# A change to a kernel

A Trainium2 kernel in raw Bass. Each change is traced through the code before it is run; then its result is given, and at the end why.

## The inputs

From the reference program:

~~~python
kernel_name = 'mk_adj_preln_d2_adj_r2_31dd20'
~~~

The reference program's inputs, by name, type and shape:

~~~text
x: float32 [5120, 64]
adj: float32 [5120, 5120]
L0_gnn_W_u: float32 [64, 64]
L0_gnn_diag_u: float32 [2048]
L0_gnn_par_u: float32 [2]
L0_gnn_W_i: float32 [64, 64]
L0_gnn_diag_i: float32 [3072]
L0_gnn_par_i: float32 [2]
L0_gnn_ln_gamma: float32 [64]
L0_gnn_ln_beta: float32 [64]
L1_gnn_weight: float32 [4, 64, 64]
L1_gnn_bias: float32 [64]
~~~

## The kernel

This version passes the check below. Parts that the changes do not touch are left out, as marked.

~~~python
import concourse.bass as bass
from concourse import mybir
from contextlib import ExitStack
F32 = mybir.dt.float32
F32R = mybir.dt.float32r
ALU = mybir.AluOpType
ACT = mybir.ActivationFunctionType
P = 128
N = 5120
D = 64
NT = N // P
NU = 2048
RB = 512
NB = N // RB
TB = RB // P
CW = 256
CR = 1024
CA = N // CR
NJ = N // CW
SA = CA * 4
OCT = 8
NO = NT // OCT
EPS = 1e-5
NR = 4
UA = NT // 2
Q_T = 16
Q_NEXT = 17
HEAD = 4
PAIRS = NB // 2
S_B = NJ * SA
S_C = S_B + NB * NB * 4
S_D = S_C + NB * (NB + 1) // 2 * 4
S_END = S_D + NB * (NB + 1) // 2 * 4
def pieces_beside(q):
    first = SA - Q_NEXT
    if q < Q_T:
        share = UA - first
        return [(1, first + n) for n in range(q * share // Q_T, (q + 1) * share // Q_T)]
    return [(2, q - Q_NEXT)] if q >= Q_NEXT else []
def build(nc, x, adj, W_u, diag_u, par_u, W_i, diag_i, par_i, gamma, beta, weight, bias, out):
    ctx = ExitStack()
    with ctx:
        def sb(name, shape, dt=F32):
            return ctx.enter_context(nc.sbuf_tensor(name, shape, dt))
        def pb(name, shape):
            return ctx.enter_context(nc.psum_tensor(name, shape, F32))
        def sem(name):
            return ctx.enter_context(nc.semaphore(name))
        nat = sb("nat", [P, NB, 2048])
        rowwise = ExitStack()
        hT = rowwise.enter_context(nc.sbuf_tensor("hT", [D, 2, OCT * P], F32))
        tmp = rowwise.enter_context(nc.sbuf_tensor("tmp", [P, OCT, D], F32))
        T0 = rowwise.enter_context(nc.sbuf_tensor("T0", [P, 2, OCT, D], F32))
        stats = rowwise.enter_context(nc.sbuf_tensor("stats", [P, 2, 2, OCT, 6], F32))
        w_ui = rowwise.enter_context(nc.sbuf_tensor("w_ui", [D, 2, D], F32))
        dg_row = rowwise.enter_context(nc.sbuf_tensor("dg_row", [NT, P], F32))
# ... lines 57 to 60 left out
        e_hl = phase_a.enter_context(nc.sbuf_tensor("e_hl", [P, NT, P], F32R))
        n_hi = phase_a.enter_context(nc.sbuf_tensor("n_hi", [P, NR, 2 * CW], F32R))
        n_lo = phase_a.enter_context(nc.sbuf_tensor("n_lo", [P, NR, 2 * CW], F32R))
        tS = phase_a.enter_context(nc.sbuf_tensor("tS", [P, CW], F32))
# ... lines 65 to 71 left out
        r_B = sb("r_B", [P, 3 * D])
# ... lines 73 to 89 left out
        hacc = early.enter_context(nc.sbuf_tensor("hacc", [P, N], F32))
        evec = early.enter_context(nc.sbuf_tensor("evec", [P, NT, D], F32))
        h0 = early.enter_context(nc.sbuf_tensor("h0", [P, NT, D], F32))
# ... lines 93 to 99 left out
        loaded = [sem(f"loaded{s}") for s in range(NB)]
# ... lines 101 to 119 left out
        acc_copied, fin_ready, fin_a, fin_v, rows_hi, rows_ready, uw_ready, t2_ready, t2_copied = (sem(n) for n in (
            "acc_copied", "fin_ready", "fin_a", "fin_v", "rows_hi", "rows_ready", "uw_ready", "t2_ready",
            "t2_copied"))
        out_ready, out_sent = sem("out_ready"), sem("out_sent")
        def f32(ap):
            return ap.bitcast(F32)
        fin4 = fin[:, :].rearrange("p (m c) -> p m c", m=TB)
        t_rows = fin[:, RB:RB + 2 * D].rearrange("p (j d) -> p j d", j=2)
        pd_row = fin[:, RB:RB + NT]
        def turned(o):
            return (acc if o % 2 == 0 else psT)[0:D, 0:2, :]
        out_v = out.rearrange("(t p) d -> p t d", p=P)
        x_v = x.rearrange("(t p) d -> p t d", p=P)
        def used_before_d(slot):
            return 2 * NB + 1 + min(NB - HEAD, slot + 1)
        block = ctx.enter_context(nc.Block())
        @block.sync
        def _(sp):
            for o in range(NO):
                tiles = slice(o * OCT, (o + 1) * OCT)
                sp.dma_start(xin[:, tiles, :], x_v[:, tiles, :]).then_inc(x_in[o], 16)
            sp.dma_start(w_ui[:, 0, :], W_u).then_inc(w_in, 16)
# ... lines 142 to 146 left out
            def slot_left(slot, uses):
                if not isinstance(uses, int):
                    sp.lower_val(uses)
                sp.wait_ge(w_in, 64)
                sp.wait_ge(slot_used[slot], uses)
            def load_a(slot, c, col, uses=None):
                dst = nat[:, slot, :].rearrange("p (m n) -> p m n", n=CW)
                src = adj_a[c, :, :, bass.ds(col, CW)]
                if uses is not None:
                    slot_left(slot, uses)
                sp.dma_start(dst, src).then_inc(loaded[slot], 16)
            def load_b(j, row, uses, slot=None):
                slot = j if slot is None else slot
                dst = nat[:, slot, :].rearrange("p (m n) -> p m n", n=RB)
                src = adj[bass.ds(row, RB), j * RB:(j + 1) * RB].rearrange("(m p) n -> p m n", p=P)
                slot_left(slot, uses)
                sp.dma_start(dst, src).then_inc(loaded[slot], 16)
            for slot in range(NB):
                load_a(slot, slot % CA, slot // CA * CW)
            with sp.Fori(1, NJ // 2) as it:
                for slot in range(NB):
                    load_a(slot, slot % CA, it * (2 * CW) + slot // CA * CW, it)
            with sp.Fori(0, NB) as r:
                for j in reversed(range(NB)):
                    load_b(j, r * RB, r + NB)
            slot = NB
            for r in range(HEAD):
                for j in reversed(range(NB - 1 - r, NB)):
                    slot -= 1
                    load_b(j, (NB - 1 - r) * RB, 2 * NB, slot)
            with sp.Fori(HEAD, NB) as r:
                row = (NB - 1) * RB - r * RB
                for j in reversed(range(NB)):
                    if j >= NB - 1 - HEAD:
                        load_b(j, row, r + (2 * NB + 1 - HEAD))
                    else:
                        with sp.If(r > NB - 2 - j):
                            load_b(j, row, r + (NB + 2 + j))
                        sp.end_ifs()
            with sp.Fori(0, PAIRS) as m:
                for j in range(NB):
                    if j <= PAIRS:
                        load_b(j, (NB - 1) * RB - m * RB, m + used_before_d(NB - 1 - j), NB - 1 - j)
                    else:
                        with sp.If(m < NB - j):
                            load_b(j, (NB - 1) * RB - m * RB, m + used_before_d(NB - 1 - j), NB - 1 - j)
                        sp.end_ifs()
                for j in range(PAIRS):
                    if j == 0:
                        load_b(j, m * RB, m + (used_before_d(j) + 1), j)
                    else:
                        with sp.If(m > j - 1):
                            load_b(j, m * RB, m + (used_before_d(j) + 1), j)
                        sp.end_ifs()
        @block.gpsimd
        def _(pool):
            nc.gpsimd.memset(ident[:, :], 0.0).then_inc(pchain, 1)
            nc.gpsimd.memset(eps[:, :], EPS).then_inc(const_ready, 1)
            pool.wait_ge(pchain, 1)
            nc.gpsimd.affine_select(out=ident[:, :], in_=ident[:, :], compare_op=ALU.not_equal, fill=1.0, base=0,
                                    pattern=[[-1, P]], channel_multiplier=1).then_inc(const_ready, 1)
            nc.gpsimd.memset(hacc[:, 0:N // 2], 0.0).then_inc(acc_free, 1)
            nc.gpsimd.memset(hacc[:, N // 2:N], 0.0).then_inc(acc_free, 1)
            nc.gpsimd.memset(r_B[:, :], 0.0).then_inc(pchain, 1)
            nc.gpsimd.memset(r_C[:, :], 0.0).then_inc(pchain, 1)
            pool.wait_ge(const_ready, 2)
            pool.wait_ge(pchain, 3)
            pool.wait_ge(w_in, 64)
            for h in (slice(0, D), slice(D, P)):
                nc.gpsimd.tensor_copy(r_sum[h, :], ident[h, h]).then_inc(consts, 1)
            nc.gpsimd.tensor_copy(r_B[0:D, 0:D], ident[0:D, 0:D]).then_inc(consts, 1)
            nc.gpsimd.tensor_copy(r_B[D:P, 2 * D:3 * D], ident[D:P, D:P]).then_inc(consts, 1)
            nc.gpsimd.tensor_copy(r_C[D:P, 0:D], ident[D:P, D:P]).then_inc(consts, 1)
            nc.gpsimd.tensor_tensor(r_B[0:D, D:2 * D], wk[0:D, 1, :], wk[0:D, 3, :], ALU.subtract).then_inc(consts, 1)
            nc.gpsimd.tensor_tensor(w_0[:, :], wk[0:D, 0, :], wk[0:D, 2, :], ALU.subtract).then_inc(consts, 1)
            nc.gpsimd.tensor_tensor(r_B[D:P, D:2 * D], wk[D:P, 2, :], wk[D:P, 2, :], ALU.add).then_inc(consts, 1)
            nc.gpsimd.tensor_tensor(r_C[D:P, D:2 * D], wk[D:P, 2, :], wk[D:P, 2, :], ALU.add).then_inc(consts, 1)
            nc.gpsimd.tensor_tensor(r_C[0:D, D:2 * D], wk[0:D, 3, :], wk[0:D, 3, :], ALU.add).then_inc(consts, 1)
            pool.wait_ge(consts, 10)
            nc.gpsimd.tensor_tensor(r_D[:, :], wk[:, 3, :], wk[:, 3, :], ALU.add).then_inc(consts, 1)
            def n_low(u, slot, m):
                pool.wait_ge(n_hi_ready, u + 1)
                nc.gpsimd.tensor_tensor(n_lo[:, m, :].unsqueeze(1), nat[:, slot, m * 2 * CW:(m + 1) * 2 * CW],
                                        f32(n_hi[:, m, :]).unsqueeze(1), ALU.subtract).then_inc(n_lo_ready, 1)
# ... lines 231 to 255 left out
            with pool.Fori(0, NB) as r:
                pool.wait_ge(rows_ready, r + 1)
                rows = bass.ds(r * TB, TB)
                nc.gpsimd.tensor_copy(uw_hi[:, rows, D:P], f32(vw_hi[:, rows, D:P])).then_inc(uw_ready, 1)
                nc.gpsimd.tensor_copy(uw_lo[:, rows, D:P], f32(vw_lo[:, rows, D:P])).then_inc(uw_ready, 1)
            with pool.Fori(0, NB) as r:
                pool.wait_ge(rows_ready, r + NB + 1)
                rows = bass.ds((NB - 1) * TB - r * TB, TB)
                nc.gpsimd.tensor_copy(vw_hi[:, rows, 0:D], f32(uw_hi[:, rows, 0:D])).then_inc(t2_copied, 1)
                nc.gpsimd.tensor_copy(vw_hi[:, rows, D:P], f32(uw_lo[:, rows, 0:D])).then_inc(t2_copied, 1)
            with pool.Fori(0, PAIRS) as m:
                for b, row in ((0, m * -1 + (NB - 1)), (1, m)):
                    pool.wait_ge(out_ready, m * 2 + (b + 1))
                    pool.dma_start(out[bass.ds(row * RB, RB), :].rearrange("(m p) d -> p m d", p=P),
                                   outacc[:, bass.ds(row * TB, TB), :]).then_inc(out_sent, 16)
            pool.wait_ge(out_sent, 16 * NB)
        @block.scalar
        def _(act):
# ... lines 274 to 279 left out
            def hi_strip(s, k):
                act.wait_ge(transposed, s + 1)
                act.wait_ge(strip_used, s - 3)
                nc.scalar.activation(hi[:, k, :], psT[:, k, :], ACT.Copy).then_inc(hi_ready, 1)
            def n_high(u, slot, m, level=None, wait=True):
                if level is not None:
                    act.wait_ge(loaded[slot], level)
                if wait:
                    act.wait_ge(n_used, u - (NR - 1))
                nc.scalar.activation(n_hi[:, m, :], nat[:, slot, m * 2 * CW:(m + 1) * 2 * CW],
                                     ACT.Copy).then_inc(n_hi_ready, 1)
            def t_copy(j):
                act.wait_ge(t_ready, j)
                nc.scalar.activation(tS[:, :], fin[:, 0:CW], ACT.Copy).then_inc(t_copied, 1)
            def t_high(j, b):
                act.wait_ge(t_row, j)
                nc.scalar.activation(tT[:, b, :, 0:D], t_rows[:, :, :], ACT.Copy).then_inc(t_hi, 1)
            act.wait_ge(const_ready, 2)
            for step in range(NO + 4):
# ... lines 299 to 303 left out
                if 0 <= o < NO:
                    act.wait_ge(rs1, o + 1)
                    for m in range(OCT):
                        last = nc.scalar.activation(h0[:, o * OCT + m, :], xin[:, o * OCT + m, :], ACT.Relu,
                                                    bias=nmr[:, 0, o % 2, m:m + 1], scale=rs[:, 0, o % 2, m:m + 1])
                    last.then_inc(h0_ready, 1)
                o = step - 4
                if 0 <= o < NO:
                    tiles = slice(o * OCT, (o + 1) * OCT)
                    act.wait_ge(e_ready, o + 1)
                    nc.scalar.activation(e_hl[:, tiles, 0:D], evec[:, tiles, :], ACT.Copy).then_inc(e_hi, 1)
                c = 0 if step == 2 else step - 3 if step > 3 else CA
                if c < CA:
                    for m in range(NR):
                        n_high(c * NR + m, c, m, 16 if m == 0 else None, wait=c > 0)
            for k in range(4):
                act.wait_ge(transposed, k + 1)
                nc.scalar.activation(hi[:, k, :], psT[:, k, :], ACT.Copy).then_inc(hi_ready, 1)
            for u in range(SA - Q_NEXT):
                n_high(UA + u, CA, u, 16 if u == 0 else None)
            t_copy(1)
            t_high(1, 0)
            for q in (0, 1):
                for _, u in pieces_beside(q):
                    n_high(UA + u, CA + u // NR, u % NR, 16 if u % NR == 0 else None)
            def block_a(j, b, level, after, ahead=True, final=False):
                for q in range(16 if final else SA):
                    if q == Q_T and not final:
                        t_copy(j + 2)
                    if q == Q_NEXT + 1 and not final:
# ... lines 334 to 346 left out
            for step in range(NO + 5):
# ... lines 348 to 379 left out
                if 0 <= o < NO:
# ... lines 381 to 383 left out
                    nc.scalar.activation(hT[:, 0, :], turned(0).rearrange("p a b -> p (a b)"),
                                         ACT.Copy).then_inc(T0_tc, 1)
            def copy_acc(strips, bank, row):
                act.wait_ge(strip_used, strips)
                if row is not None:
                    act.wait_ge(fin_ready, row)
                nc.scalar.activation(accS[:, :], acc[:, bank, :], ACT.Copy).then_inc(acc_copied, 1)
            def event_b(row):
                rows = bass.ds(row * TB, TB)
                act.wait_ge(fin_ready, row + 1)
                nc.scalar.activation(vw_hi[:, rows, D:P], fin4[:, :, 0:D], ACT.Copy).then_inc(rows_hi, 1)
                nc.scalar.activation(part[:, rows, :], fin4[:, :, 2 * D:3 * D], ACT.Copy).then_inc(fin_a, 1)
            def event_c(r):
                rows = bass.ds((NB - 1) * TB - r * TB, TB)
                act.wait_ge(t2_ready, r + 1)
                nc.scalar.activation(uw_hi[:, rows, 0:D], t2[:, :, :], ACT.Copy).then_inc(rows_hi, 1)
            def row_of_strips(base, chunks, bank, done, event=None, urgent=False):
                copy_acc(base, bank, done)
                if event is not None and urgent:
                    event()
                for k in range(4):
                    hi_strip(base + (4 + k), k)
                    if k == 1 and event is not None and not urgent:
                        event()
                if not isinstance(chunks, int) or chunks > 1:
                    with act.Fori(1, chunks) as c:
                        for k in range(4):
                            hi_strip(base + c * 4 + (4 + k), k)
            for k in range(4):
                hi_strip(S_B + k, k)
            with act.Fori(0, NB) as c:
                for k in range(4):
                    hi_strip(c * 4 + (S_B + 4 + k), k)
            row_of_strips(S_B + 4 * NB, NB, 0, None, lambda: event_b(0))
            with act.Fori(1, PAIRS) as q:
                for b in (0, 1):
                    base = act.snap(q * (8 * NB) + (S_B + 4 * NB * b))
                    row_of_strips(base, NB, 1 - b, q * 2 + (b - 1), lambda: event_b(q * 2 + (b - 1)))
            row_of_strips(S_C, 1, 1, NB - 1, lambda: event_b(NB - 1), urgent=True)
            act.wait_ge(uw_zeroed, 2)
            for r in range(1, HEAD):
                row_of_strips(S_C + 2 * r * (r + 1), r + 1, 1 - r % 2, NB + r - 1, lambda: event_c(r - 1), urgent=r == 1)
            with act.Fori(HEAD // 2, PAIRS) as q:
                for b in (0, 1):
                    r = q * 2 + b
                    base = act.snap(r * (r + 1) * 2 + S_C)
                    row_of_strips(base, r + 1, 1 - b, r + (NB - 1), lambda: event_c(r - 1))
            row_of_strips(S_D, NB, 1, 2 * NB - 1, lambda: event_c(NB - 1), urgent=True)
            row_of_strips(S_D + 4 * NB, 1, 0, 2 * NB)
            with act.Fori(1, PAIRS - 1) as m:
                base = act.snap(m * (4 * (NB + 1)) + S_D)
                row_of_strips(base, NB - m, 1, m * 2 + (2 * NB - 1))
                base = act.snap(m * (4 * NB) + (S_D + 4 * NB))
                row_of_strips(base, m + 1, 0, m * 2 + 2 * NB)
            end = S_END - 4 * (NB + 1)
            row_of_strips(end, PAIRS + 1, 1, 3 * NB - 3)
            row_of_strips(S_END - 4 * PAIRS, PAIRS - 1, 0, 3 * NB - 2)
            copy_acc(S_END, 1, 3 * NB - 1)
        @block.vector
        def _(dve):
            link_at = [0]
            def link(ins):
                link_at[0] += 1
                ins.then_inc(dchain, 1)
                dve.wait_ge(dchain, link_at[0])
            def statistics(src, which, b, done):
                for m in range(OCT):
                    last = nc.vector.bn_stats(stats[:, which, b, m, :], src(m))
                link(last)
                for m in range(OCT):
                    last = nc.vector.bn_aggr(mv[:, which, b, m, :], stats[:, which, b, m, :])
                last.then_inc(done, 1)
            def scales(which, b, done):
                link(nc.vector.reciprocal(rs[:, which, b, :], std[:, which, b, :]))
                nc.vector.scalar_tensor_tensor(out=nmr[:, which, b, :], in0=mv[:, which, b, :, 0], scalar=-1.0,
                                               in1=rs[:, which, b, :], op0=ALU.mult, op1=ALU.mult).then_inc(done, 1)
# ... lines 460 to 503 left out
            def lo_strip(s, k):
                dve.wait_ge(hi_ready, s + 1)
                nc.vector.tensor_tensor(lo[:, k, :], psT[:, k, :], f32(hi[:, k, :]), ALU.subtract).then_inc(lo_ready, 1)
            def t_low(j, b):
                dve.wait_ge(t_hi, j)
                nc.vector.tensor_tensor(tT[:, b, :, D:P], t_rows[:, :, :], f32(tT[:, b, :, 0:D]),
                                        ALU.subtract).then_inc(t_split, 1)
            def add_group(j, g, b):
                dve.wait_ge(acc_free, j * 10 + 2)
                dve.wait_ge(strip_used, j * SA + g * 2 + 2)
                rows = bass.ds(g * RB, RB)
                nc.vector.tensor_tensor(hacc[:, rows], acc[:, b, :], hacc[:, rows], ALU.add).then_inc(acc_free, 1)
# ... lines 516 to 581 left out
            dve.wait_ge(T0_out, NO)
            def event_b(row):
                rows = bass.ds(row * TB, TB)
                dve.wait_ge(fin_a, row + 1)
                nc.vector.tensor_tensor(vw_lo[:, rows, D:P], fin4[:, :, 0:D], f32(vw_hi[:, rows, D:P]),
                                        ALU.subtract).then_inc(rows_ready, 1)
                nc.vector.tensor_tensor(outacc[:, rows, :], fin4[:, :, D:2 * D], outacc[:, rows, :],
                                        ALU.add).then_inc(fin_v, 1)
            def event_c(r):
                rows = bass.ds((NB - 1) * TB - r * TB, TB)
                dve.wait_ge(fin_ready, r + (NB + 1))
                dve.wait_ge(fin_a, NB)
                dve.wait_ge(rows_ready, r + NB)
                nc.vector.tensor_tensor(t2[:, :, :], fin4[:, :, 0:D], part[:, rows, :], ALU.add).then_inc(dchain, 1)
                dve.wait_ge(dchain, r * 2 + (link_at[0] + 1))
                nc.vector.scalar_tensor_tensor(out=t2[:, :, :], in0=t2[:, :, :], scalar=2.0,
                                               in1=f32(vw_hi[:, rows, 0:D]),
                                               op0=ALU.mult, op1=ALU.subtract).then_inc(dchain, 1)
                dve.wait_ge(dchain, r * 2 + (link_at[0] + 2))
                nc.vector.tensor_tensor(t2[:, :, :], t2[:, :, :], f32(vw_lo[:, rows, 0:D]),
                                        ALU.subtract).then_inc(t2_ready, 1)
                nc.vector.tensor_tensor(outacc[:, rows, :], fin4[:, :, D:2 * D], outacc[:, rows, :],
                                        ALU.add).then_inc(fin_v, 1)
                dve.wait_ge(rows_hi, r + (NB + 1))
                nc.vector.tensor_tensor(uw_lo[:, rows, 0:D], t2[:, :, :], f32(uw_hi[:, rows, 0:D]),
                                        ALU.subtract).then_inc(rows_ready, 1)
            def event_d(r, n):
                rows = bass.ds(r * TB, TB)
                dve.wait_ge(fin_ready, n + (2 * NB + 1))
                nc.vector.tensor_tensor(outacc[:, rows, :], fin4[:, :, 0:D], outacc[:, rows, :],
                                        ALU.add).then_inc(out_ready, 1)
            def row_of_strips(base, chunks, event, urgent=False):
                if urgent:
                    event()
                for k in range(4):
                    lo_strip(base + (4 + k), k)
                    if k == 1 and not urgent:
                        event()
                if not isinstance(chunks, int) or chunks > 1:
                    with dve.Fori(1, chunks) as c:
                        for k in range(4):
                            lo_strip(base + c * 4 + (4 + k), k)
            for k in range(4):
                lo_strip(S_B + k, k)
            with dve.Fori(0, NB) as c:
                for k in range(4):
                    lo_strip(c * 4 + (S_B + 4 + k), k)
            with dve.Fori(1, NB) as r:
                row_of_strips(dve.snap(r * (4 * NB) + S_B), NB, lambda: event_b(r - 1))
            row_of_strips(S_C, 1, lambda: event_b(NB - 1), urgent=True)
            dve.wait_ge(fin_v, NB)
            row_of_strips(S_C + 4, 2, lambda: event_c(0), urgent=True)
            with dve.Fori(2, NB) as r:
                row_of_strips(dve.snap(r * (r + 1) * 2 + S_C), r + 1, lambda: event_c(r - 1))
            row_of_strips(S_D, NB, lambda: event_c(NB - 1), urgent=True)
            dve.wait_ge(fin_v, 2 * NB)
            row_of_strips(S_D + 4 * NB, 1, lambda: event_d(NB - 1, 0))
            with dve.Fori(1, PAIRS - 1) as m:
                row_of_strips(dve.snap(m * (4 * (NB + 1)) + S_D), NB - m, lambda: event_d(m - 1, m * 2 - 1))
                row_of_strips(dve.snap(m * (4 * NB) + (S_D + 4 * NB)), m + 1, lambda: event_d(m * -1 + (NB - 1), m * 2))
            row_of_strips(S_END - 4 * (NB + 1), PAIRS + 1, lambda: event_d(PAIRS - 2, NB - 3))
            row_of_strips(S_END - 4 * PAIRS, PAIRS - 1, lambda: event_d(PAIRS, NB - 2))
            event_d(PAIRS - 1, NB - 1)
        @block.tensor
        def _(pe):
            mm = nc.tensor.matmul
            pe.wait_ge(const_ready, 2)
            def turn(src, o, done):
                for m in range(OCT):
                    last = nc.tensor.transpose(turned(o)[:, m // 4, m % 4 * P:(m % 4 + 1) * P], src[:, m, :],
                                               ident[:, :])
                last.then_inc(done, 1)
            def times(w, o, dst, done):
                for m in range(OCT):
                    last = mm(dst[:, m * D:(m + 1) * D], hT[:, o % 2, m * P:(m + 1) * P], w, start=True, stop=True)
                last.then_inc(done, 1)
# ... lines 658 to 694 left out
            def t_finish(j):
                pe.wait_ge(t_copied, j)
                for i in range(2):
                    last = mm(t_rows[:, i, :], tS[:, i * P:(i + 1) * P], r_sum[:, :], start=True, stop=True)
                last.then_inc(t_row, 1)
            def transpose_a(slot, k):
                for m in range(4):
                    at = ((k // 2) * 4 + m) * CW + (k % 2) * P
                    last = nc.tensor.transpose(psT[:, k, m * P:(m + 1) * P], nat[:, slot, at:at + P], ident[:, :])
                last.then_inc(transposed, 1)
            def block_a(j, b, last_block=False, ahead_two=True):
                slot0, next0 = b * CA, (1 - b) * CA
                for q in range(SA):
# ... lines 708 to 719 left out
                    if ahead and k == 3:
                        first.then_inc(slot_used[next_slot], 1)
                    mm(acc[:, bank, :], tT[:, b, tile, :], lo[:, k, :], start=False, stop=tile == 1).then_inc(strip_used, 1)
                    if not last_block:
# ... lines 724 to 740 left out
            for step in range(NO + 4):
# ... lines 742 to 750 left out
                if 0 <= o < NO:
# ... lines 752 to 758 left out
                    times(w_0[:, :], 0, fin[:, o % 2 * RB:(o % 2 + 1) * RB], T0_w)
            def transpose_b(slot, k, level=None):
                if level is not None:
                    pe.wait_ge(loaded[slot], level)
                for m in range(TB):
                    at = m * RB + k * P
                    last = nc.tensor.transpose(psT[:, k, m * P:(m + 1) * P], nat[:, slot, at:at + P], ident[:, :])
                last.then_inc(transposed, 1)
            def products(phase, j, k, bank, start, stop, leaves=None):
# ... lines 768 to 779 left out
                last.then_inc(strip_used, 1)
            def finish(row, rhs):
                pe.wait_ge(acc_copied, row + 1)
                for m in range(TB):
                    last = mm(fin4[:, m, 0:rhs.shape[1]], accS[:, m * P:(m + 1) * P], rhs[:, :], start=True, stop=True)
                last.then_inc(fin_ready, 1)
            def chunk(phase, j, bank, strip, ahead, level, first=False, last=False, close=None, urgent=False,
                      prior=None):
                def t(k):
                    if ahead is not None:
                        pe.wait_ge(lo_ready, strip + (k + 1))
                        transpose_b(ahead, k, level if k == 0 else None)
                def p(k):
                    if ahead is None:
                        pe.wait_ge(lo_ready, strip + (k + 1))
                    leaves = None
                    if k == 3 and ahead is not None:
                        leaves = slot_used[ahead]
                    if k == 0 and prior is not None:
                        leaves = slot_used[prior]
                    products(phase, j, k, bank, first and k == 0, last and k == 3, leaves)
                t(0)
                if close is not None and urgent:
                    t(1)
                    close()
                    p(0)
                else:
                    p(0)
                    t(1)
                p(1)
                if close is not None and not urgent:
                    close()
                for k in (2, 3):
                    t(k)
                    p(k)
            def level_b(r):
                return r * 16 + 16 * (NB + 1)
# ... lines 817 to 820 left out
            for k in range(4):
                transpose_b(NB - 1, k, level_b(0) if k == 0 else None)
            def row_b(r, b, base, **head):
                chunk("B", NB - 1, b, base, NB - 2, level_b(r), first=True, **head)
                for j in reversed(range(1, NB - 1)):
                    if j == NB - 3 + b and "close" in head:
                        pe.wait_ge(rows_ready, r)
                        pe.wait_ge(fin_v, r)
                    chunk("B", j, b, base + 4 * (NB - 1 - j), j - 1, level_b(r))
                chunk("B", 0, b, base + 4 * (NB - 1), NB - 1, level_b(r + 1), last=True)
            row_b(0, 0, S_B, prior=NB - 1)
            row_b(1, 1, S_B + 4 * NB, close=lambda: finish(0, r_B))
            with pe.Fori(1, PAIRS) as q:
                for b in (0, 1):
                    row_b(q * 2 + b, b, pe.snap(q * (8 * NB) + (S_B + 4 * NB * b)),
                          close=lambda: finish(q * 2 + (b - 1), r_B))
            def close_last_b():
                finish(NB - 1, r_B)
                pe.wait_ge(uw_ready, 2 * NB)
            def close_c(r):
                pe.wait_ge(fin_v, r + (NB - 1))
                pe.wait_ge(fin_a, NB)
                finish(r + (NB - 1), r_C)
            def close_first_c():
                close_c(1)
                pe.wait_ge(rows_ready, NB + 1)
            strip, slot = S_C, NB - 1
            for r in range(HEAD):
                for j in reversed(range(NB - 1 - r, NB)):
                    slot -= 1
                    ahead, level = (slot, 16 * (2 * NB + 1)) if slot >= 0 else (NB - 1, 16 * (2 * NB + 2))
                    head = {}
                    if j == NB - 1:
                        head = dict(close=[close_last_b, close_first_c, lambda: close_c(2), lambda: close_c(3)][r],
                                    urgent=r < 2)
                    elif j > NB - 1 - r:
                        pe.wait_ge(rows_ready, 2 * NB - j)
                    chunk("C", j, r % 2, strip, ahead, level, first=j == NB - 1, last=j == NB - 1 - r, **head)
                    strip += 4
            def level_c(j, r):
                return r * 16 + 16 * (2 * NB + 2 - HEAD + min(0, j - (NB - 1 - HEAD)))
            with pe.Fori(HEAD // 2, PAIRS) as q:
                for b in (0, 1):
                    r = q * 2 + b
                    base = pe.snap(r * (r + 1) * 2 + S_C)
                    def more(j, **head):
                        if j < NB - 1:
                            pe.wait_ge(rows_ready, 2 * NB - j)
                        chunk("C", j, b, base + 4 * (NB - 1 - j), j - 1, level_c(j - 1, r), first=j == NB - 1, **head)
                    def diagonal(j):
                        chunk("C", j, b, base + 4 * (NB - 1 - j), NB - 1, level_c(NB - 1, r + 1), last=True)
                    more(NB - 1, close=lambda: close_c(r))
                    for j in reversed(range(NB - HEAD - b, NB - 1)):
                        more(j)
                    for n in range(HEAD // 2, PAIRS):
                        j = NB - 1 - 2 * n - b
                        with pe.If(q == n):
                            diagonal(j)
                        pe.end_ifs()
                        if n < PAIRS - 1:
                            with pe.If(q > n):
                                more(j)
                                more(j - 1)
                            pe.end_ifs()
            def level_d(slot, m):
                return m * 16 + 16 * (used_before_d(slot) + 1)
            def close_last_c():
                pe.wait_ge(fin_v, 2 * NB - 1)
                finish(2 * NB - 1, r_C)
                pe.wait_ge(t2_copied, 2 * NB)
            def close_d(n):
                if isinstance(n, int) and n == 0:
                    pe.wait_ge(fin_v, 2 * NB)
                else:
                    pe.wait_ge(out_ready, n)
                finish(n + 2 * NB, r_D)
            def long_row(m, base, **head):
                def more(j, **head):
                    chunk("D", j, 0, base + 4 * j, NB - 2 - j, level_d(NB - 2 - j, m), first=j == 0, **head)
                def diagonal(j):
                    chunk("D", j, 0, base + 4 * j, 0, level_d(0, m + 1), last=True)
                more(0, **head)
                if isinstance(m, int):
                    for j in range(1, NB - 1 - m):
                        more(j)
                    diagonal(NB - 1 - m)
                    return
                for j in range(1, PAIRS + 1):
                    more(j)
                for j in range(PAIRS + 1, NB - 1):
                    with pe.If(m == NB - 1 - j):
                        diagonal(j)
                    pe.end_ifs()
                    if j < NB - 2:
                        with pe.If(m < NB - 1 - j):
                            more(j)
                        pe.end_ifs()
            def short_row(m, base, head):
                def more(j, **head):
                    chunk("D", j, 1, base + 4 * j, j + 1, level_d(j + 1, m) + 16, first=j == 0, **head)
                def diagonal(j, **head):
                    end = isinstance(m, int) and m == PAIRS - 1
                    chunk("D", j, 1, base + 4 * j, None if end else NB - 1, None if end else level_d(NB - 1, m + 1),
                          last=True, **head)
                if isinstance(m, int):
                    if m == 0:
                        diagonal(0, first=True, **head)
                        return
                    more(0, **head)
                    for j in range(1, m):
                        more(j)
                    diagonal(m)
                    return
                more(0, **head)
                for j in range(1, PAIRS - 1):
                    with pe.If(m == j):
                        diagonal(j)
                    pe.end_ifs()
                    if j < PAIRS - 2:
                        with pe.If(m > j):
                            more(j)
                        pe.end_ifs()
            long_row(0, S_D, close=close_last_c, urgent=True)
            short_row(0, S_D + 4 * NB, dict(close=lambda: close_d(0)))
            with pe.Fori(1, PAIRS - 1) as m:
                long_row(m, pe.snap(m * (4 * (NB + 1)) + S_D), close=lambda: close_d(m * 2 - 1))
                short_row(m, pe.snap(m * (4 * NB) + (S_D + 4 * NB)), dict(close=lambda: close_d(m * 2)))
            long_row(PAIRS - 1, S_END - 4 * (NB + 1), close=lambda: close_d(NB - 3))
            short_row(PAIRS - 1, S_END - 4 * PAIRS, dict(close=lambda: close_d(NB - 2)))
            pe.wait_ge(out_ready, NB - 1)
            finish(3 * NB - 1, r_D)
_NAMES = ["x", "adj", "L0_gnn_W_u", "L0_gnn_diag_u", "L0_gnn_par_u", "L0_gnn_W_i", "L0_gnn_diag_i", "L0_gnn_par_i",
          "L0_gnn_ln_gamma", "L0_gnn_ln_beta", "L1_gnn_weight", "L1_gnn_bias"]
def kernel(**inputs):
    import numpy as np
# ... lines 956 to 960 left out
    for name in _NAMES:
        a = np.ascontiguousarray(inputs[name])
        arrays[f"in_{name}"] = a
        args.append(nc.dram_tensor(f"in_{name}", a.shape, mb.dt.from_np(a.dtype), kind="ExternalInput").ap())
    args.append(nc.dram_tensor("result", (N, D), F32, kind="ExternalOutput").ap())
# ... lines 966 to 969 left out
~~~

## The check

Each version is built for the chip and then run in the instruction-level simulator with its race detector on. The run must end, and the outputs must be finite and agree with the reference within bounds. A version can fail by a data race, a semaphore race, a deadlock, NaN or inf, wrong values, a read of memory that it has not written, or a refusal by the build. The simulator fills memory that was never written with NaN and refuses most reads of bytes that still belong to an earlier tile. The race detector takes semaphore waits and drains, with what follows from them, as order. Queue order serves between TensorE's matmuls and transposes, except in the row-tile case below; on another engine it does not order a compute instruction's write after an earlier compute instruction's read, whatever the distance. It also counts as data races, when nothing orders them, two engines on one PSUM bank and 32-partition quadrant, reads included; two matmuls from different row tiles of one tiling mode into one bank and quadrant; and two Pool instructions in which different Q7 cores both read or both write the same 16 partitions, the cores being counted from each operand's start partition. A wait on an engine's compute instruction covers its earlier compute instructions. Most reads of SBUF or PSUM bytes last written under another tensor's name are refused, padding included.

## Change 1, to the kernel above

~~~diff
--- before.py
+++ after.py
@@ -26,6 +26,7 @@
 Q_T = 16
 Q_NEXT = 17
 HEAD = 4
+LEAD = [(8, 8), (9, 9), (7, 7), (8, 9), (7, 9), (7, 8)]
 PAIRS = NB // 2
 S_B = NJ * SA
 S_C = S_B + NB * NB * 4
@@ -132,6 +133,7 @@
         x_v = x.rearrange("(t p) d -> p t d", p=P)
         def used_before_d(slot):
             return 2 * NB + 1 + min(NB - HEAD, slot + 1)
+        head_c = LEAD + [(NB - HEAD, j) for j in reversed(range(NB - HEAD, NB))]
         block = ctx.enter_context(nc.Block())
         @block.sync
         def _(sp):
@@ -169,11 +171,8 @@
             with sp.Fori(0, NB) as r:
                 for j in reversed(range(NB)):
                     load_b(j, r * RB, r + NB)
-            slot = NB
-            for r in range(HEAD):
-                for j in reversed(range(NB - 1 - r, NB)):
-                    slot -= 1
-                    load_b(j, (NB - 1 - r) * RB, 2 * NB, slot)
+            for n, (row, j) in enumerate(head_c):
+                load_b(j, row * RB, 2 * NB, NB - 1 - n)
             with sp.Fori(HEAD, NB) as r:
                 row = (NB - 1) * RB - r * RB
                 for j in reversed(range(NB)):
@@ -184,19 +183,20 @@
                             load_b(j, row, r + (NB + 2 + j))
                         sp.end_ifs()
             with sp.Fori(0, PAIRS) as m:
-                for j in range(NB):
+                for j in reversed(range(NB)):
                     if j <= PAIRS:
-                        load_b(j, (NB - 1) * RB - m * RB, m + used_before_d(NB - 1 - j), NB - 1 - j)
+                        load_b(j, (NB - 1) * RB - m * RB, m + used_before_d(j))
                     else:
                         with sp.If(m < NB - j):
-                            load_b(j, (NB - 1) * RB - m * RB, m + used_before_d(NB - 1 - j), NB - 1 - j)
+                            load_b(j, (NB - 1) * RB - m * RB, m + used_before_d(j))
                         sp.end_ifs()
                 for j in range(PAIRS):
+                    slot = NB - 1 - j
                     if j == 0:
-                        load_b(j, m * RB, m + (used_before_d(j) + 1), j)
+                        load_b(j, m * RB, m + (used_before_d(slot) + 1), slot)
                     else:
                         with sp.If(m > j - 1):
-                            load_b(j, m * RB, m + (used_before_d(j) + 1), j)
+                            load_b(j, m * RB, m + (used_before_d(slot) + 1), slot)
                         sp.end_ifs()
         @block.gpsimd
         def _(pool):
@@ -307,15 +307,15 @@
                         last = nc.scalar.activation(h0[:, o * OCT + m, :], xin[:, o * OCT + m, :], ACT.Relu,
                                                     bias=nmr[:, 0, o % 2, m:m + 1], scale=rs[:, 0, o % 2, m:m + 1])
                     last.then_inc(h0_ready, 1)
+                c = 0 if step == 2 else step - 4 if step > 4 else CA
+                if c < CA:
+                    for m in range(NR):
+                        n_high(c * NR + m, c, m, 16 if m == 0 else None, wait=c > 0)
                 o = step - 4
                 if 0 <= o < NO:
                     tiles = slice(o * OCT, (o + 1) * OCT)
                     act.wait_ge(e_ready, o + 1)
                     nc.scalar.activation(e_hl[:, tiles, 0:D], evec[:, tiles, :], ACT.Copy).then_inc(e_hi, 1)
-                c = 0 if step == 2 else step - 3 if step > 3 else CA
-                if c < CA:
-                    for m in range(NR):
-                        n_high(c * NR + m, c, m, 16 if m == 0 else None, wait=c > 0)
             for k in range(4):
                 act.wait_ge(transposed, k + 1)
                 nc.scalar.activation(hi[:, k, :], psT[:, k, :], ACT.Copy).then_inc(hi_ready, 1)
@@ -419,26 +419,27 @@
                 for b in (0, 1):
                     base = act.snap(q * (8 * NB) + (S_B + 4 * NB * b))
                     row_of_strips(base, NB, 1 - b, q * 2 + (b - 1), lambda: event_b(q * 2 + (b - 1)))
-            row_of_strips(S_C, 1, 1, NB - 1, lambda: event_b(NB - 1), urgent=True)
+            row_of_strips(S_C, 2, 1, NB - 1, lambda: event_b(NB - 1))
             act.wait_ge(uw_zeroed, 2)
-            for r in range(1, HEAD):
-                row_of_strips(S_C + 2 * r * (r + 1), r + 1, 1 - r % 2, NB + r - 1, lambda: event_c(r - 1), urgent=r == 1)
+            row_of_strips(S_C + 8, 2, 1, NB, lambda: event_c(0), urgent=True)
+            row_of_strips(S_C + 16, 2, 0, NB + 1, lambda: event_c(1))
+            row_of_strips(S_C + 24, 4, 1, NB + 2, lambda: event_c(2))
             with act.Fori(HEAD // 2, PAIRS) as q:
                 for b in (0, 1):
                     r = q * 2 + b
                     base = act.snap(r * (r + 1) * 2 + S_C)
-                    row_of_strips(base, r + 1, 1 - b, r + (NB - 1), lambda: event_c(r - 1))
-            row_of_strips(S_D, NB, 1, 2 * NB - 1, lambda: event_c(NB - 1), urgent=True)
-            row_of_strips(S_D + 4 * NB, 1, 0, 2 * NB)
+                    row_of_strips(base, r + 1, b, r + (NB - 1), lambda: event_c(r - 1))
+            row_of_strips(S_D, NB, 0, 2 * NB - 1, lambda: event_c(NB - 1))
+            row_of_strips(S_D + 4 * NB, 1, 1, 2 * NB)
             with act.Fori(1, PAIRS - 1) as m:
                 base = act.snap(m * (4 * (NB + 1)) + S_D)
-                row_of_strips(base, NB - m, 1, m * 2 + (2 * NB - 1))
+                row_of_strips(base, NB - m, 0, m * 2 + (2 * NB - 1))
                 base = act.snap(m * (4 * NB) + (S_D + 4 * NB))
-                row_of_strips(base, m + 1, 0, m * 2 + 2 * NB)
+                row_of_strips(base, m + 1, 1, m * 2 + 2 * NB)
             end = S_END - 4 * (NB + 1)
-            row_of_strips(end, PAIRS + 1, 1, 3 * NB - 3)
-            row_of_strips(S_END - 4 * PAIRS, PAIRS - 1, 0, 3 * NB - 2)
-            copy_acc(S_END, 1, 3 * NB - 1)
+            row_of_strips(end, PAIRS + 1, 0, 3 * NB - 3)
+            row_of_strips(S_END - 4 * PAIRS, PAIRS - 1, 1, 3 * NB - 2)
+            copy_acc(S_END, 0, 3 * NB - 1)
         @block.vector
         def _(dve):
             link_at = [0]
@@ -628,12 +629,13 @@
                     lo_strip(c * 4 + (S_B + 4 + k), k)
             with dve.Fori(1, NB) as r:
                 row_of_strips(dve.snap(r * (4 * NB) + S_B), NB, lambda: event_b(r - 1))
-            row_of_strips(S_C, 1, lambda: event_b(NB - 1), urgent=True)
+            row_of_strips(S_C, 2, lambda: event_b(NB - 1))
             dve.wait_ge(fin_v, NB)
-            row_of_strips(S_C + 4, 2, lambda: event_c(0), urgent=True)
-            with dve.Fori(2, NB) as r:
+            row_of_strips(S_C + 8, 2, lambda: event_c(0), urgent=True)
+            row_of_strips(S_C + 16, 2, lambda: event_c(1))
+            with dve.Fori(HEAD - 1, NB) as r:
                 row_of_strips(dve.snap(r * (r + 1) * 2 + S_C), r + 1, lambda: event_c(r - 1))
-            row_of_strips(S_D, NB, lambda: event_c(NB - 1), urgent=True)
+            row_of_strips(S_D, NB, lambda: event_c(NB - 1))
             dve.wait_ge(fin_v, 2 * NB)
             row_of_strips(S_D + 4 * NB, 1, lambda: event_d(NB - 1, 0))
             with dve.Fori(1, PAIRS - 1) as m:
@@ -834,29 +836,25 @@
                 for b in (0, 1):
                     row_b(q * 2 + b, b, pe.snap(q * (8 * NB) + (S_B + 4 * NB * b)),
                           close=lambda: finish(q * 2 + (b - 1), r_B))
-            def close_last_b():
-                finish(NB - 1, r_B)
-                pe.wait_ge(uw_ready, 2 * NB)
             def close_c(r):
                 pe.wait_ge(fin_v, r + (NB - 1))
                 pe.wait_ge(fin_a, NB)
                 finish(r + (NB - 1), r_C)
-            def close_first_c():
-                close_c(1)
-                pe.wait_ge(rows_ready, NB + 1)
-            strip, slot = S_C, NB - 1
-            for r in range(HEAD):
-                for j in reversed(range(NB - 1 - r, NB)):
-                    slot -= 1
-                    ahead, level = (slot, 16 * (2 * NB + 1)) if slot >= 0 else (NB - 1, 16 * (2 * NB + 2))
-                    head = {}
-                    if j == NB - 1:
-                        head = dict(close=[close_last_b, close_first_c, lambda: close_c(2), lambda: close_c(3)][r],
-                                    urgent=r < 2)
-                    elif j > NB - 1 - r:
-                        pe.wait_ge(rows_ready, 2 * NB - j)
-                    chunk("C", j, r % 2, strip, ahead, level, first=j == NB - 1, last=j == NB - 1 - r, **head)
-                    strip += 4
+            for n, (row, j) in enumerate(head_c):
+                slot = NB - 2 - n
+                ahead, level = (slot, 16 * (2 * NB + 1)) if slot >= 0 else (NB - 1, 16 * (2 * NB + 2))
+                head = {}
+                if n == 0:
+                    head = dict(close=lambda: finish(NB - 1, r_B))
+                elif n % 2 == 0 and n <= len(LEAD):
+                    head = dict(close=lambda: close_c(n // 2), urgent=n == 2)
+                if row == j:
+                    pe.wait_ge(uw_ready, 2 * j + 2)
+                else:
+                    pe.wait_ge(rows_ready, 2 * NB - j)
+                of_row = [q for q, c in enumerate(head_c) if c[0] == row]
+                chunk("C", j, 1 if row in (NB - 1, NB - 3) else 0, S_C + 4 * n, ahead, level, first=n == of_row[0],
+                      last=n == of_row[-1], **head)
             def level_c(j, r):
                 return r * 16 + 16 * (2 * NB + 2 - HEAD + min(0, j - (NB - 1 - HEAD)))
             with pe.Fori(HEAD // 2, PAIRS) as q:
@@ -866,9 +864,10 @@
                     def more(j, **head):
                         if j < NB - 1:
                             pe.wait_ge(rows_ready, 2 * NB - j)
-                        chunk("C", j, b, base + 4 * (NB - 1 - j), j - 1, level_c(j - 1, r), first=j == NB - 1, **head)
+                        chunk("C", j, 1 - b, base + 4 * (NB - 1 - j), j - 1, level_c(j - 1, r), first=j == NB - 1,
+                              **head)
                     def diagonal(j):
-                        chunk("C", j, b, base + 4 * (NB - 1 - j), NB - 1, level_c(NB - 1, r + 1), last=True)
+                        chunk("C", j, 1 - b, base + 4 * (NB - 1 - j), NB - 1, level_c(NB - 1, r + 1), last=True)
                     more(NB - 1, close=lambda: close_c(r))
                     for j in reversed(range(NB - HEAD - b, NB - 1)):
                         more(j)
@@ -887,51 +886,58 @@
             def close_last_c():
                 pe.wait_ge(fin_v, 2 * NB - 1)
                 finish(2 * NB - 1, r_C)
-                pe.wait_ge(t2_copied, 2 * NB)
             def close_d(n):
                 if isinstance(n, int) and n == 0:
                     pe.wait_ge(fin_v, 2 * NB)
                 else:
                     pe.wait_ge(out_ready, n)
                 finish(n + 2 * NB, r_D)
-            def long_row(m, base, **head):
-                def more(j, **head):
-                    chunk("D", j, 0, base + 4 * j, NB - 2 - j, level_d(NB - 2 - j, m), first=j == 0, **head)
+            def long_row(m, base, close):
                 def diagonal(j):
-                    chunk("D", j, 0, base + 4 * j, 0, level_d(0, m + 1), last=True)
-                more(0, **head)
+                    chunk("D", j, 1, base, j - 1, level_d(j - 1, m), first=True, close=close)
+                def more(j):
+                    strip = base - 4 * m + 4 * (NB - 1 - j)
+                    if j:
+                        chunk("D", j, 1, strip, j - 1, level_d(j - 1, m))
+                    else:
+                        chunk("D", j, 1, strip, NB - 1, level_d(NB - 1, m) + 16, last=True)
                 if isinstance(m, int):
-                    for j in range(1, NB - 1 - m):
+                    if m == 0:
+                        pe.wait_ge(t2_copied, 2)
+                    diagonal(NB - 1 - m)
+                    for j in reversed(range(NB - 1 - m)):
+                        if m == 0:
+                            pe.wait_ge(t2_copied, 2 * (NB - j))
                         more(j)
-                    diagonal(NB - 1 - m)
                     return
-                for j in range(1, PAIRS + 1):
-                    more(j)
-                for j in range(PAIRS + 1, NB - 1):
-                    with pe.If(m == NB - 1 - j):
-                        diagonal(j)
-                    pe.end_ifs()
+                for j in reversed(range(PAIRS + 1, NB - 1)):
                     if j < NB - 2:
                         with pe.If(m < NB - 1 - j):
                             more(j)
                         pe.end_ifs()
-            def short_row(m, base, head):
+                    with pe.If(m == NB - 1 - j):
+                        diagonal(j)
+                    pe.end_ifs()
+                for j in reversed(range(PAIRS + 1)):
+                    more(j)
+            def short_row(m, base, close):
                 def more(j, **head):
-                    chunk("D", j, 1, base + 4 * j, j + 1, level_d(j + 1, m) + 16, first=j == 0, **head)
+                    chunk("D", j, 0, base + 4 * j, NB - 2 - j, level_d(NB - 2 - j, m) + 16, first=j == 0, **head)
                 def diagonal(j, **head):
                     end = isinstance(m, int) and m == PAIRS - 1
-                    chunk("D", j, 1, base + 4 * j, None if end else NB - 1, None if end else level_d(NB - 1, m + 1),
+                    ahead = NB - 2 - j
+                    chunk("D", j, 0, base + 4 * j, None if end else ahead, None if end else level_d(ahead, m + 1),
                           last=True, **head)
                 if isinstance(m, int):
                     if m == 0:
-                        diagonal(0, first=True, **head)
+                        diagonal(0, first=True, close=close)
                         return
-                    more(0, **head)
+                    more(0, close=close)
                     for j in range(1, m):
                         more(j)
                     diagonal(m)
                     return
-                more(0, **head)
+                more(0, close=close)
                 for j in range(1, PAIRS - 1):
                     with pe.If(m == j):
                         diagonal(j)
@@ -940,13 +946,13 @@
                         with pe.If(m > j):
                             more(j)
                         pe.end_ifs()
-            long_row(0, S_D, close=close_last_c, urgent=True)
-            short_row(0, S_D + 4 * NB, dict(close=lambda: close_d(0)))
+            long_row(0, S_D, close_last_c)
+            short_row(0, S_D + 4 * NB, lambda: close_d(0))
             with pe.Fori(1, PAIRS - 1) as m:
-                long_row(m, pe.snap(m * (4 * (NB + 1)) + S_D), close=lambda: close_d(m * 2 - 1))
-                short_row(m, pe.snap(m * (4 * NB) + (S_D + 4 * NB)), dict(close=lambda: close_d(m * 2)))
-            long_row(PAIRS - 1, S_END - 4 * (NB + 1), close=lambda: close_d(NB - 3))
-            short_row(PAIRS - 1, S_END - 4 * PAIRS, dict(close=lambda: close_d(NB - 2)))
+                long_row(m, pe.snap(m * (4 * (NB + 1)) + S_D), lambda: close_d(m * 2 - 1))
+                short_row(m, pe.snap(m * (4 * NB) + (S_D + 4 * NB)), lambda: close_d(m * 2))
+            long_row(PAIRS - 1, S_END - 4 * (NB + 1), lambda: close_d(NB - 3))
+            short_row(PAIRS - 1, S_END - 4 * PAIRS, lambda: close_d(NB - 2))
             pe.wait_ge(out_ready, NB - 1)
             finish(3 * NB - 1, r_D)
 _NAMES = ["x", "adj", "L0_gnn_W_u", "L0_gnn_diag_u", "L0_gnn_par_u", "L0_gnn_W_i", "L0_gnn_diag_i", "L0_gnn_par_i",
~~~

### Trace

1. The hunks in diff order.
 - Constants: `LEAD`, and `head_c` of ten (row, j) pairs: (8,8),(9,9),(7,7),(8,9),(7,9),(7,8),(6,9),(6,8),(6,7),(6,6).
 - Sync: the head loads follow `head_c` into slots 9..0. Phase D long rows load j=9..0 into slot j, short rows load j into slot 9-j.
 - Scalar, phase A: `n_high` moves ahead of the `e_hl` copy, with `step - 4` for `step - 3`.
 - Scalar, C and D: head rows become 2, 2, 2, 4 chunks; banks of `acc` in `copy_acc` flip.
 - Vector: the same chunk counts and `event_b`/`event_c` positions.
 - TensorE head: `close_last_b` and `close_first_c` go; new waits on `uw_ready` and `rows_ready`.
 - TensorE C loop: bank `1 - b`.
 - TensorE D: `t2_copied` leaves `close_last_c`; long rows start at the diagonal; short rows walk slots 9-j.

2. Constants: NB=10, PAIRS=5, S_B=400, S_C=800, S_D=1020, S_END=1240. `block_a`, `kernel`, `products` and `t_product` are partly left out; operand choice inside `products` is not guessed.

3. Phase A on ScalarE. Old order: e0 n1 e1 n2 e2 n3 e3 n4 e4. New: step 4 gives e0, step 5 gives n1 e1, and step 8 gives n4 e4. The e/n sequence is identical, and c=0 stays at step 2. Only the step's statistics and relu work now precedes n_c. Could that work wait on n_c? The printed wait is `rs1`, which follows the x statistics; lines 299-303 are left out. No printed cycle appears.

4. Head slots. Sync waits `slot_used` 20 per slot (10 in A, 10 in B), so each load makes `loaded` 21*16. TensorE expects `16 * (2 * NB + 1)` = 336 for slots 8..0; slot 9 comes from B's last chunk with `level_b(10)` = 160+176 = 336. For n=9, slot -1 becomes slot 9 at 22*16, which is the r=4 C load. All agree.

5. Head banks. Rows 9 and 7 use bank 1, rows 8 and 6 bank 0. B row 9 left bank 1.
 - n=0 (8,8) writes bank 0, whose B row 8 copy was waited in `finish(8)`; ScalarE meanwhile copies bank 1.
 - n=0's close waits `acc_copied` 10, so n=1 may open bank 1.
 - n=2 (7,7) opens bank 1 while row 9's C sum needs copying. It is `urgent`: `close_c(1)` waits `acc_copied` 11 before p(0), and that copy waits `strip_used` 808, the end of n=1. Ordered both ways.
 - n=3 ends row 8; `copy_acc(816, 0, 11)` runs beside n=4 on bank 1; n=4's close waits 12. Only n=6 reopens bank 0.
 - `copy_acc(824, 1, 12)` runs beside bank 0; n=6's close waits 13 before r=4 opens bank 1.
 The open groups of rows 8 and 7 lie in different banks. By the Trainium skill (PSUM), `first_mm` clears only the bank it writes, so neither destroys the other's partial sum.

6. Does n=1 deadlock on `uw_ready` 20? It needs `rows_ready` 10 from `event_b(9)`, now after the second strip. n=0 runs t(0), p(0), t(1), p(1), then `finish(9)`. ScalarE does strips 804, 805, then waits `fin_ready` 10; VectorE does 804, 805, then waits `fin_a` 10. Both strips were transposed before the close, so Pool gets its row 9. n=0 needs only `uw_ready` 18, and Pool's later write is row 9, not row 8. The wait also covers earlier Pool work; any zeroing by Pool in lines 231-255 would precede it, while those lines are not printed.

7. The `event_c` chain. `event_c(0)` is urgent: VectorE needs `fin_ready` 11 from n=2, whose t(1) needs only `lo_ready` 810, made in the preceding two-chunk call (strips 804..811). ScalarE copies first, then waits `t2_ready` 1. n=3 waits `rows_ready` 11.
 `event_c(1)`: n=4 transposes 820 and 821, then closes; both other engines reach the event after those strips. n=5 waits 12.
 `event_c(2)` follows n=6; n=8 waits 13. VectorE's loop from 3 has base 824, chunks 4, then 840.
 Is a `uw` row overwritten while a diagonal product reads it? Rows 9, 8, 7 were read at n=1, 0, 2; their writes follow `strip_used` 808, 816, 824 through `copy_acc`. VectorE's `uw_lo` writes follow `rows_hi`. Closed.

8. `fin` reuse. `finish(9)` follows `fin_v` 9 waited in B row 9. `finish(10)` waits `fin_v` 10 and `fin_a` 10; `finish(11)` and `finish(12)` wait `fin_v` 11 and 12. `accS` is overwritten only after the previous `fin_ready`.

9. C loop banks. Row 6 is bank 0; r=4 (b=0) copies bank b=0 and writes 1; r=5 copies 1 and writes 0; r=9 ends in 0. D's first copy takes bank 0 and the long row opens bank 1, already copied for `finish(18)`. Short rows use 0, and `copy_acc(S_END, 0, 29)` matches.

10. D slots. `used_before_d` is 27 for slots 5..9 and 26, 25, 24, 23, 22 for 4..0. Iteration m loads slots 0..9-m for the long row, 9..9-m for the short. Slot 9-m is loaded twice, so long uses are m+used and short uses m+used+1.
 m=0: C ends with `level_c(9,10)` = 448 = 28*16 for slot 9, the long diagonal. `more(0)` asks slot 9 at 28*16+16; its second load gives 29.
 m=1: the short row of m=0 asks slot 8 at `level_d(8,1)` = 16+448 = 29*16, the long load of m=1.
 m=2: the Ifs give `diagonal(7)`, then `more(6)`, then 5..0. m=4: diagonal 5, more 4..0, and the last short diagonal has no ahead.
 Load order equals use order, so Sync is not stuck behind an unused slot.

11. D strips. `base - 4 * m + 4 * (NB - 1 - j)` gives base+4 for (m=0,j=8), (m=1,j=7), (m=4,j=4). Call totals still cover 1020 to 1240. `4 * m` puts the constant left of a register; passing code has `NB - m` but no such product, so a small builder doubt remains.

12. Closing inside an If, and Sync lowering the row first inside an If: could a value from a branch not taken be reused? The earlier C code has `diagonal(j)` and `more(j)` in sibling Ifs waiting on the same `base + 4 * (NB - 1 - j)` strips, so sharing between branches is already exercised for wait values. For the DMA row the printed code is less direct evidence.

13. `t2_copied`. Pool copies row 9-r after `rows_ready` r+11, two increments each; chunk j waits `2 * (NB - j)`: row 9 at 2, row 0 at 20. Row 0 depends on `event_c(9)`, reached after strips 1024, 1025 and `close_last_c` in the diagonal chunk, which itself needs only 2. No cycle. Later long and short rows inherit 20.

14. Values. Every C pair with j>=row and D pair with j<=row appears once; first and last flags sit on each group's ends.

15. No fault follows from the printed lines. The riskiest access is n=2's opening of bank 1 beside the copy of row 9, closed by the urgent `close_c(1)` and its `acc_copied` 11 wait. The expected result is a pass, with residual doubt about register lowering and hidden lines.

Verdict before the run: it passes the check (chance of passing: 83 in 100).

### Result

The version was refused by the build.

~~~text
negative_wait: it waits on a semaphore against a negative constant, or a register that may be negative, for which a chip waits for ever: leave such a wait out: ['PE_tmp_9037', 'PE_tmp_9051', 'PE_tmp_9060', 'PE_tmp_9069', 'PE_tmp_9149', 'PE_tmp_9163', 'PE_tmp_9172', 'PE_tmp_9181', 'PE_tmp_9259', 'PE_tmp_9273', 'PE_tmp_9282', 'PE_tmp_9291', 'PE_tmp_9300', 'PE_
loaded_wait: it waits on a semaphore against a value that is loaded from memory and that nothing bounds; a chip waits for ever on a negative one: load it with value_load(min_val=, max_val=), which asserts them, or wait against max(value, 0): ['PE_tmp_9037', 'PE_tmp_9051', 'PE_tmp_9060', 'PE_tmp_9069', 'PE_tmp_9149', 'PE_tmp_9163', 'PE_tmp_9172', 'PE_tmp_9181', 'PE_tmp_9259', 'PE_tmp_9273', 'PE_tmp_9282', 'PE_tmp_9291', 'PE_tmp_9300', 'PE_
~~~

## Trying a fix

Both refusals, `negative_wait` and `loaded_wait`, start with `PE_tmp_9037`; both lists are cut at `PE_tmp_9300`. So the registers are TensorE's, and their value has no proven lower bound. The likely source is `chunk`'s `pe.wait_ge(lo_ready, strip + (k + 1))` with `strip = base - 4 * m + 4 * (NB - 1 - j)` in the changed `long_row`. The names fit four waits each for `more(7)`, `more(6)`, `more(5)`, then `more(4)`; the diagonals, which wait on plain `base`, leave gaps. The value never is negative: for m 1 to 3 `base` is at least 1064. Only the subtraction of a register hides that. A repair can give the same strip by additions: `base - 4 * m` equals `m * (4 * NB) + S_D` for every m, 0 and 4 included. No other printed wait subtracts a register.

~~~diff
--- before.py
+++ after.py
@@ -897,5 +897,5 @@
                     chunk("D", j, 1, base, j - 1, level_d(j - 1, m), first=True, close=close)
                 def more(j):
-                    strip = base - 4 * m + 4 * (NB - 1 - j)
+                    strip = m * (4 * NB) + (S_D + 4 * (NB - 1 - j))
                     if j:
                         chunk("D", j, 1, strip, j - 1, level_d(j - 1, m))
~~~

The new strip is a positive multiple of the loop register plus a positive constant, the form that `short_row`'s snapped base and `level_d` already use, so its bound is plain. The counts stay: 1020 + 4 * (9 - j) at m=0, 1180 + 4 * (9 - j) at m=4. The risk left is a second fault hidden by the refusal, in the order of phases C and D or in a register first lowered inside an `If`; the trace found none in the printed lines. Chance of passing: 82 in 100.

The patched version passed the check.

The run confirms that the rewritten `strip` is accepted and that the version passes; the patched version was not run on a chip. The tie between the listed registers and the calls of `more` was read from their spacing, and only the repair bears it out. The awaited counts are the same for every m, so the patched program waits as the refused one was meant to, and only the build's check is quieted: no order is added and no part of the change is given up.

## Why change 1 failed

The rule comes from the message: the build must be able to see that a register in a wait cannot be negative. Before the change, `long_row` only added `4 * j` to a snapped sum, so no register was subtracted. The true range of the changed value is safe, 1060 to 1140 for m = 1 to 3 before the constants are added. How the builder loses the bound is not printed, nor is why `loaded_wait` speaks of a value loaded from memory; as far as the cut lists show, it names the same registers, and both refusals went with the one line.

On a chip. The build refuses this version, so no program exists and nothing reaches a chip.

The trace in hindsight. Step 11 went wrong. It quoted `base - 4 * m + 4 * (NB - 1 - j)`, computed correct strip numbers, and kept only "a small builder doubt" about the constant standing left of a register. The product's order was not the point. What went unchecked was a wait value formed by subtracting one register from another. The printed code shows the contrast: every other base in a register that reaches `strip` in `chunk` is a `pe.snap` of sums and products, followed only by added constants, and descending values elsewhere, such as `m * -1 + (NB - 1)`, are affine in one loop variable. The printed code does not state the builder's negative-wait check.

Step 12 looked at register waits only for sharing between branches, not for their sign or bounds. Step 15 wrongly expected a pass and ranked bank 1's reopening as the riskiest access, although the one new form of wait arithmetic was in step 11. The slot levels in step 10 and the strip counts stand unchanged in the patched version, which passed.

To carry over. When a change builds a semaphore wait value inside a register loop, check that its form lets the builder see a non-negative bound, not only that its true values are right. Here, subtracting a multiple of the loop register from a `snap` of a value built on that register was refused, while a positive multiple of the loop register plus positive constants passed.
